# A change to a kernel

A Trainium2 kernel in Tile for eight cores. Each change is traced through the code before it is run; then its result is given, and at the end why.

## The inputs

From the reference program:

~~~python
kernel_name = 'mk_sandwich_d1_jaxref_r8_8ca1ba'
~~~

The reference program's inputs, by name, type and shape, before any split over the cores:

~~~text
L0_attn_x: bfloat16 [32, 256, 128]
L0_attn_A: bfloat16 [128]
L0_attn_B_w: bfloat16 [128, 128]
L0_attn_Wo: bfloat16 [128, 128]
L0_attn_bo: bfloat16 [128]
L0_ffn_gate_w: bfloat16 [8, 128]
L0_ffn_wg: bfloat16 [8, 512, 128]
L0_ffn_wu: bfloat16 [8, 512, 128]
L0_ffn_wd: bfloat16 [8, 128, 512]
~~~

## The kernel

This version passes the check below.

~~~python
from concourse import mybir, bass
from concourse.masks import make_identity
F32 = mybir.dt.float32
BF = mybir.dt.bfloat16
U32 = mybir.dt.uint32
A = mybir.AluOpType
AF = mybir.ActivationFunctionType
P = 128
NB = 4
T = 256
NT = 8
NE = 8
ID = 512
EPS = 1e-5
NEWTON = 3
NEWTON_TOL = 0.03
def input_shard_spec():
    c = ("core_a", "core_b", "hbm")
    return {
        "L0_attn_x": (c, None, None),
        "L0_ffn_wg": (c, None, None),
        "L0_ffn_wu": (c, None, None),
        "L0_ffn_wd": (c, None, None),
    }
def kernel(tc, ins, outs):
    nc = tc.nc
    V, S, G, TE = nc.vector, nc.scalar, nc.gpsimd, nc.tensor
    out = outs[0]
    groups = [list(range(8))]
    import contextlib
    es = contextlib.ExitStack()
    with es:
        cp = es.enter_context(tc.sbuf_pool(name="const", bufs=1))
        wk = es.enter_context(tc.sbuf_pool(name="work", bufs=2))
        dr = es.enter_context(tc.tile_pool(name="dram", bufs=1, space=bass.MemoryType.DRAM))
        ps = es.enter_context(tc.psum_pool(name="ps", bufs=1))
        x = cp.tile([P, NB, 2, P], BF, name="x")
        bw = cp.tile([P, P], BF, name="bw")
        wo = cp.tile([P, P], BF, name="wo")
        gw = cp.tile([NE, P], BF, name="gw")
        a_in = cp.tile([P, 1], BF, name="a_in")
        boc = cp.tile([P, 1], BF, name="boc")
        wgn = cp.tile([P, 4, P], BF, name="wgn")
        wun = cp.tile([P, 4, P], BF, name="wun")
        wdn = cp.tile([P, 4, P], BF, name="wdn")
        borow = cp.tile([1, 144], BF, name="borow")
        xv = ins["L0_attn_x"].rearrange("b (p i) h -> p b i h", i=2)
        nc.sync.dma_start(out=x[:, 0:2], in_=xv[:, 0:2])
        nc.scalar.dma_start(out=a_in[:], in_=ins["L0_attn_A"][:].unsqueeze(1))
        nc.scalar.dma_start(out=bw[:], in_=ins["L0_attn_B_w"][:, :])
        nc.sync.dma_start(out=wgn[:], in_=ins["L0_ffn_wg"][0].rearrange("(c p) h -> p c h", p=P))
        nc.sync.dma_start(out=wun[:], in_=ins["L0_ffn_wu"][0].rearrange("(c p) h -> p c h", p=P))
        nc.sync.dma_start(out=wdn[:], in_=ins["L0_ffn_wd"][0].rearrange("h (c p) -> h c p", p=P))
        nc.sync.dma_start(out=x[:, 2:4], in_=xv[:, 2:4])
        nc.sync.dma_start(out=gw[:], in_=ins["L0_ffn_gate_w"][:, :])
        nc.sync.dma_start(out=wo[:], in_=ins["L0_attn_Wo"][:, :])
        nc.sync.dma_start(out=boc[:], in_=ins["L0_attn_bo"][:].unsqueeze(1))
        nc.sync.dma_start(out=borow[:, 0:P], in_=ins["L0_attn_bo"][:].unsqueeze(0))
        zero1 = cp.tile([P, 1], F32, name="zero1")
        V.memset(zero1[:], 0.0)
        exp_warm = cp.tile([P, 1], F32, name="exp_warm")
        S.activation(exp_warm[:], zero1[:], AF.Exp)
        ones1 = cp.tile([1, P], BF, name="ones1")
        V.memset(ones1[:], 1.0)
        mhalf = cp.tile([P, 2], F32, name="mhalf")
        V.memset(mhalf[:], -0.5)
        half = cp.tile([P, 1], F32, name="half")
        V.memset(half[:], 0.5)
        idf = cp.tile([P, P], F32, name="idf")
        idb = cp.tile([P, P], BF, name="idb")
        make_identity(nc, idf[:])
        iota8 = cp.tile([P, NE], F32, name="iota8")
        G.iota(iota8[:], pattern=[[1, NE]], base=0, channel_multiplier=0, allow_small_or_imprecise_dtypes=True)
        st1 = cp.tile([P, NB, 2, 6], F32, name="st1")
        mv1 = cp.tile([P, NB, 2, 2], F32, name="mv1")
        rs1 = cp.tile([P, NB, 2], F32, name="rs1")
        sd1 = cp.tile([P, NB, 2], F32, name="sd1")
        xn = cp.tile([P, NB, 2, P], F32, name="xn")
        xnT = cp.tile([P, NB, T], F32, name="xnT")
        d = cp.tile([P, 1], F32, name="d")
        rd = cp.tile([P, 1], F32, name="rd")
        af = cp.tile([P, 1], F32, name="af")
        nd = cp.tile([P, 1], F32, name="nd")
        silu_warm = cp.tile([P, 1], F32, name="silu_warm")
        bst = cp.tile([P, 6], F32, name="bst")
        bmv = cp.tile([P, 2], F32, name="bmv")
        bwc = cp.tile([P, P], F32, name="bwc")
        bwT = cp.tile([P, P], F32, name="bwT")
        e1 = cp.tile([P, 4], F32, name="e1")
        gd = cp.tile([P, 1], F32, name="gd")
        def rstd(rs, mv, b):
            V.tensor_scalar(mv[:, b, :, 1], mv[:, b, :, 1], EPS, None, A.add)
            G.tensor_tensor(rs[:, b], mv[:, b, :, 1], mhalf[:], A.pow)
        def ln1_stats(b):
            for i in range(2):
                V.bn_stats(st1[:, b, i, :], x[:, b, i, :])
            for i in range(2):
                V.bn_aggr(mv1[:, b, i, :], st1[:, b, i, :])
            rstd(rs1, mv1, b)
        def ln1(b):
            tp = ps.tile([P, 2, P], F32, name="tp", tag=("gp", "up")[b % 2], bufs=2)
            for i in range(2):
                V.tensor_scalar(xn[:, b, i, :], x[:, b, i, :], rs1[:, b, i : i + 1], None, A.mult)
                TE.transpose(tp[:, i, :], xn[:, b, i, :], idf[:])
            S.copy(xnT[:, b].rearrange("h (p i) -> h i p", i=2), tp[:])
        ln1_stats(0)
        V.tensor_scalar(af[:], a_in[:], 10.0, None, A.min)
        S.activation(d[:], af[:], AF.Exp, scale=-1.0)
        S.activation(rd[:], af[:], AF.Exp)
        S.activation(silu_warm[:], d[:], AF.Silu)
        V.bn_stats(bst[:], bw[:])
        V.tensor_copy(idb[:], idf[:])
        V.bn_aggr(bmv[:], bst[:])
        V.tensor_scalar(bwc[:], bw[:], bmv[:, 0:1], rd[:, 0:1], A.subtract, A.mult)
        trp = ps.tile([P, P], F32, name="trp", tag="up", bufs=2)
        TE.transpose(trp[:], bwc[:], idf[:])
        ln1_stats(1)
        V.tensor_scalar(nd[:], d[:], -1.0, None, A.mult)
        V.tensor_scalar(e1[:, 0:1], d[:], -1.0, 1.0, A.mult, A.add)
        V.tensor_tensor(e1[:, 1:2], e1[:, 0:1], e1[:, 0:1], A.mult)
        V.scalar_tensor_tensor(e1[:, 2:3], bmv[:, 1:2], 256.0, e1[:, 1:2], A.mult, A.add)
        G.tensor_tensor(e1[:, 3:4], e1[:, 2:3], half[:], A.pow)
        ln1(0)
        V.tensor_copy(bwT[:], trp[:])
        ln1(1)
        V.tensor_tensor(gd[:], e1[:, 3:4], e1[:, 0:1], A.subtract)
        V.tensor_scalar(gd[:], gd[:], -0.5, 1.0, A.mult, A.add)
        V.tensor_scalar(gd[:], gd[:], d[:, 0:1], 0.0, A.mult, A.max)
        V.tensor_scalar(gd[:], gd[:], 1.0, None, A.min)
        zh = [ps.tile([P, 2, T], F32, name=f"zh{b}", tag=f"z{b}", bufs=1) for b in range(NB)]
        def bx(b):
            TE.matmul(zh[b][:, 0, :], lhsT=bwT[:], rhs=xnT[:, b], start=True, stop=False, skip_group_check=True)
        wmine = cp.tile([P, 12, P], BF, name="wmine")
        wall = cp.tile([P, NE, 12, P], BF, name="wall")
        def g_weights():
            tq = [None] * 3
            for q, src in enumerate((wgn, wun, wdn)):
                tq[q] = ps.tile([P, 4, P], BF, name="tq", tag=("gp", "up")[q % 2], bufs=2)
                for c in range(4):
                    TE.transpose(tq[q][:, c, :], src[:, c, :], idb[:])
                yield
                (V.tensor_copy if q == 1 else S.copy)(wmine[:, 4 * q : 4 * q + 4, :], tq[q][:])
            yield
            wm2 = wmine[:].rearrange("p a b -> p (a b)")
            wa2 = wall[:].rearrange("p e a b -> p e (a b)")
            with tc.collective(replica_groups=groups, shared_outs=[wa2], sems=1) as cc:
                (recv,) = cc.sems
                inc = cc.remote_dma_broadcast_einops(wa2, wm2, remote_sem=recv, repeat="R p f -> S p R f")
                cc.wait_inc(recv, inc, acquire=[wa2])
        dl = [cp.tile([P, NB, T], BF, name=f"dl{k}") for k in range(NEWTON + 1)]
        def advance(b, dk):
            TE.matmul(zh[b][:, 0, 1:T], lhsT=idb[:], rhs=dk[:, 0 : T - 1], start=False, stop=True, skip_group_check=True)
            TE.matmul(zh[b][:, 1, :], lhsT=idb[:], rhs=dk[:], start=False, stop=True, skip_group_check=True)
        def g_step(b, h, dk):
            f = wk.tile([P, T], F32, name="f", bufs=4)
            S.activation(f[:], zh[b][:, 0, :], AF.Tanh, scale=d[:, 0:1])
            q = wk.tile([P, T], F32, name="q", bufs=4)
            S.activation(q[:], f[:], AF.Square)
            yield
            jj = wk.tile([P, T], F32, name="jj", bufs=4)
            G.tensor_scalar(jj[:], q[:], nd[:, 0:1], d[:, 0:1], A.mult, A.add)
            r = wk.tile([P, T], F32, name="r", bufs=4)
            V.tensor_tensor(r[:], f[:], h, A.subtract)
            yield
            V.tensor_tensor_scan(dk, jj[:], r[:], 0.0, A.mult, A.add)
            yield
        def g_start(b):
            g0 = wk.tile([P, T], F32, name="g0", bufs=4)
            V.tensor_tensor_scan(g0[:], gd[:, 0:1].to_broadcast([P, T]), zh[b][:, 0, :], 0.0, A.mult, A.add)
            yield
            S.activation(dl[0][:, b], g0[:], AF.Tanh, scale=d[:, 0:1])
            yield
            advance(b, dl[0][:, b])
            yield
        def g_newton(b):
            bx(b)
            yield
            yield from g_start(b)
            for k in range(1, NEWTON + 1):
                yield from g_step(b, zh[b][:, 1, :] if k > 1 else dl[0][:, b], dl[k][:, b])
                if k < NEWTON:
                    advance(b, dl[k][:, b])
                    yield
        dmx = cp.tile([P, 2], F32, name="dmx")
        dfl = cp.tile([P, 1], F32, name="dfl")
        flg = cp.tile([1, 1], mybir.dt.int32, name="flg")
        def last_step(g):
            V.tensor_reduce(dmx[:, g : g + 1], dl[NEWTON][:, 2 * g : 2 * g + 2].rearrange("p b t -> p (b t)"), mybir.AxisListType.X, A.max, apply_absolute_value=True)
        def g_check():
            last_step(0)
            yield
            last_step(1)
            yield
            V.tensor_tensor(dfl[:], dmx[:, 0:1], dmx[:, 1:2], A.max)
            V.tensor_scalar(dfl[:], dfl[:], NEWTON_TOL, None, A.is_gt)
            yield
            fp = ps.tile([1, 1], F32, name="fp", tag="z2", bufs=1)
            TE.matmul(fp[:], lhsT=dfl[:], rhs=half[:], start=True, stop=True)
            yield
            V.tensor_scalar(flg[:], fp[:], 2.0, None, A.mult)
        def more_newton():
            for b in range(NB):
                zh[b] = ps.tile([P, 2, T], F32, name=f"zx{b}", tag=("gp", "up")[b % 2], bufs=2)
                bx(b)
            for b in range(NB):
                serial(g_start(b))
            with tc.For_i(0, T, 1):
                for b in range(NB):
                    serial(g_step(b, zh[b][:, 1, :], dl[0][:, b]))
                    advance(b, dl[0][:, b])
            for b in range(NB):
                hs = wk.tile([P, T], F32, name="hs", bufs=1)
                V.tensor_copy(hs[:], zh[b][:, 1, :])
                for k in range(NEWTON + 1):
                    V.tensor_copy(dl[k][:, b], hs[:])
                    if k < NEWTON:
                        V.tensor_tensor(hs[:], hs[:], dl[k][:, b], A.subtract)
        gst = cp.tile([NE, 6], F32, name="gst")
        gmv = cp.tile([NE, 2], F32, name="gmv")
        gwc = cp.tile([NE, P], F32, name="gwc")
        gwT = cp.tile([P, NE], F32, name="gwT")
        wof = cp.tile([P, P], F32, name="wof")
        bof = cp.tile([P, 1], F32, name="bof")
        wog = cp.tile([P, 144], BF, name="wog")
        def g_gate():
            V.bn_stats(gst[:], gw[:])
            V.bn_aggr(gmv[:], gst[:])
            V.tensor_scalar(gwc[:], gw[:], gmv[:, 0:1], None, A.subtract)
            G.tensor_copy(wof[:], wo[:])
            G.tensor_copy(bof[:], boc[:])
            yield
            gt = ps.tile([P, NE], F32, name="gt", tag="up", bufs=2)
            TE.transpose(gt[:], gwc[:], idf[0:NE, 0:NE])
            wt = ps.tile([P, P], BF, name="wt", tag="gp", bufs=2)
            TE.transpose(wt[:], wo[:], idb[:])
            yield
            S.copy(gwT[:], gt[:])
            S.copy(wog[:, 0:P], wt[:])
            yield
            pg = ps.tile([P, 2, NE], F32, name="pg", tag="up", bufs=2)
            TE.matmul(pg[:, 0, :], lhsT=wof[:], rhs=gwT[:], start=True, stop=True)
            TE.matmul(pg[0:1, 1, :], lhsT=bof[:], rhs=gwT[:], start=True, stop=True)
            yield
            S.copy(wog[:, P : P + NE], pg[:, 0, :])
            S.copy(borow[:, P : P + NE], pg[0:1, 1, :])
            yield
            V.tensor_tensor(wog[:, P + NE :], pg[:, 0, :], wog[:, P : P + NE], A.subtract)
            V.tensor_tensor(borow[:, P + NE :], pg[0:1, 1, :], borow[:, P : P + NE], A.subtract)
        lxs = cp.tile([P, NB, 2, NE], F32, name="lxs")
        def g_lx(bs):
            lx = ps.tile([P, 2, 2, NE], F32, name="lx", tag="gp", bufs=2)
            for j, b in enumerate(bs):
                for i in range(2):
                    TE.matmul(lx[:, j, i, :], lhsT=xnT[:, b, i::2], rhs=gwT[:], start=True, stop=True)
                G.tensor_tensor(sd1[:, b], mv1[:, b, :, 1], rs1[:, b], A.mult)
                yield
            sl = slice(bs[0], bs[0] + 2)
            V.tensor_tensor(lxs[:, sl], lx[:], sd1[:, sl].unsqueeze(3).to_broadcast([P, 2, 2, NE]), A.mult)
        def g_ln1(b):
            for i in range(2):
                V.bn_stats(st1[:, b, i, :], x[:, b, i, :])
                yield
            for i in range(2):
                V.bn_aggr(mv1[:, b, i, :], st1[:, b, i, :])
            rstd(rs1, mv1, b)
            yield
            yield
            tp = ps.tile([P, 2, P], F32, name="tp", tag=("gp", "up")[b % 2], bufs=2)
            for i in range(2):
                V.tensor_scalar(xn[:, b, i, :], x[:, b, i, :], rs1[:, b, i : i + 1], None, A.mult)
            yield
            for i in range(2):
                TE.transpose(tp[:, i, :], xn[:, b, i, :], idf[:])
            yield
            S.copy(xnT[:, b].rearrange("h (p i) -> h i p", i=2), tp[:])
            yield
        x1 = cp.tile([P, NB, 2, P], F32, name="x1")
        xr = cp.tile([P, NB, 2, P], F32, name="xr")
        cst = cp.tile([P, NB, 2], F32, name="cst")
        st2 = cp.tile([P, NB, 2, 6], F32, name="st2")
        mv2 = cp.tile([P, NB, 2, 2], F32, name="mv2")
        rs2 = cp.tile([P, NB, 2], F32, name="rs2")
        st3 = cp.tile([P, NB, 2, 6], F32, name="st3")
        mv3 = cp.tile([P, NB, 2, 2], F32, name="mv3")
        rs3 = cp.tile([P, NB, 2], F32, name="rs3")
        nm3 = cp.tile([P, NB, 2], F32, name="nm3")
        xm = cp.tile([P, NB, 2, P], BF, name="xm")
        xmb = cp.tile([P, NB, T], BF, name="xmb")
        la = cp.tile([P, NB, 2, 2, NE], F32, name="la")
        lg = cp.tile([P, NB, 2, NE], F32, name="lg")
        v8 = cp.tile([P, NB, 2, 8], F32, name="v8")
        i8 = cp.tile([P, NB, 2, 8], U32, name="i8")
        p1 = cp.tile([P, NB, 2], F32, name="p1")
        pw = cp.tile([P, NB, 2, 2], F32, name="pw")
        wa = cp.tile([P, NB, 2, NE], F32, name="wa")
        wb = cp.tile([P, NB, 2, NE], F32, name="wb")
        wts = cp.tile([P, NB, 2 * NE], BF, name="wts")
        wtT = cp.tile([2 * NE, NB, P], BF, name="wtT")
        wdr = [dr.tile([NE, 2, P], BF, name=f"wdr{b}") for b in range(NB)]
        wbc = cp.tile([P, NB, NE, T], BF, name="wbc")
        xw = cp.tile([P, NB, NE, T], BF, name="xw")
        aps = [None] * NB
        def g_proj(b, tag):
            ap = aps[b] = ps.tile([P, 2, 256], F32, name="ap", tag=tag, bufs=2 if tag in ("gp", "up") else 1)
            for i in range(2):
                TE.matmul(ap[:, i, 0:144], lhsT=ones1[:], rhs=borow[:], start=i == 0, stop=False, skip_group_check=True)
            for k in range(NEWTON):
                for i in range(2):
                    TE.matmul(ap[:, i, 0:144], lhsT=dl[k][:, b, i::2], rhs=wog[:], start=False, stop=False, skip_group_check=True)
            yield
        def g_mid(b, tag):
            ap = aps[b]
            for i in range(2):
                TE.matmul(ap[:, i, 0:144], lhsT=dl[NEWTON][:, b, i::2], rhs=wog[:], start=False, stop=True, skip_group_check=True)
            yield
            for i in range(2):
                V.bn_stats(st2[:, b, i, :], ap[:, i, 0:P])
            for i in range(2):
                V.bn_aggr(mv2[:, b, i, :], st2[:, b, i, :])
            rstd(rs2, mv2, b)
            yield
            yield
            for i in range(2):
                V.scalar_tensor_tensor(x1[:, b, i, :], ap[:, i, 0:P], rs2[:, b, i : i + 1], x[:, b, i, :], A.mult, A.add)
            for i in range(2):
                V.bn_stats(st3[:, b, i, :], x1[:, b, i, :])
            for i in range(2):
                V.bn_aggr(mv3[:, b, i, :], st3[:, b, i, :])
            rstd(rs3, mv3, b)
            yield
            V.tensor_tensor(la[:, b].rearrange("p i a e -> p i (a e)"), ap[:, :, P:144], rs2[:, b].unsqueeze(2).to_broadcast([P, 2, 2 * NE]), A.mult)
            V.tensor_tensor(lg[:, b], la[:, b, :, 0, :], la[:, b, :, 1, :], A.add)
            V.tensor_tensor(lg[:, b], lg[:, b], lxs[:, b], A.add)
            V.scalar_tensor_tensor(cst[:, b], mv2[:, b, :, 0], -1.0, rs2[:, b], A.mult, A.mult)
            for i in range(2):
                V.max(v8[:, b, i, :], lg[:, b, i, :])
            yield
            V.scalar_tensor_tensor(nm3[:, b], mv3[:, b, :, 0], -1.0, rs3[:, b], A.mult, A.mult)
            for i in range(2):
                S.activation(xm[:, b, i, :], x1[:, b, i, :], AF.Identity, scale=rs3[:, b, i : i + 1], bias=nm3[:, b, i : i + 1])
            for i in range(2):
                V.max_index(i8[:, b, i, :], v8[:, b, i, :], lg[:, b, i, :])
            io = iota8[:].unsqueeze(1).to_broadcast([P, 2, NE])
            V.tensor_tensor(wa[:, b], io, i8[:, b, :, 0:1].to_broadcast([P, 2, NE]), A.is_equal)
            V.tensor_tensor(wb[:, b], io, i8[:, b, :, 1:2].to_broadcast([P, 2, NE]), A.is_equal)
            G.tensor_tensor(p1[:, b], v8[:, b, :, 0], v8[:, b, :, 1], A.subtract)
            G.tensor_tensor(p1[:, b], p1[:, b], rs3[:, b], A.mult)
            S.activation(p1[:, b], p1[:, b], AF.Tanh, scale=0.5)
            yield
            tp = ps.tile([P, 2, P], BF, name="trx", tag=tag, bufs=2 if tag in ("gp", "up") else 1)
            for i in range(2):
                TE.transpose(tp[:, i, :], xm[:, b, i, :], idb[:])
            G.tensor_scalar(pw[:, b, 0, :], p1[:, b], 0.5, 0.5, A.mult, A.add)
            G.tensor_scalar(pw[:, b, 1, :], p1[:, b], -0.5, 0.5, A.mult, A.add)
            G.tensor_tensor(wa[:, b], wa[:, b], pw[:, b, 0, :].unsqueeze(2).to_broadcast([P, 2, NE]), A.mult)
            G.tensor_tensor(wb[:, b], wb[:, b], pw[:, b, 1, :].unsqueeze(2).to_broadcast([P, 2, NE]), A.mult)
            G.tensor_tensor(wts[:, b].rearrange("p (e i) -> p i e", i=2), wa[:, b], wb[:, b], A.add)
            yield
            V.tensor_copy(xmb[:, b].rearrange("h (i p) -> h i p", i=2), tp[:])
            yield
            tw = ps.tile([2 * NE, P], BF, name="tw", tag=tag, bufs=2 if tag in ("gp", "up") else 1)
            TE.transpose(tw[:], wts[:, b], idb[:])
            yield
            V.tensor_copy(wtT[:, b], tw[:])
            nc.sync.dma_start(out=wdr[b][:].rearrange("e i p -> (e i) p"), in_=wtT[:, b])
            nc.sync.dma_start(out=wbc[:, b].rearrange("p e t -> p (e t)"), in_=wdr[b][:].rearrange("e i p -> (e i p)").partition_broadcast(P))
            yield
        def g_route(b):
            for c in range(4):
                sl = slice(2 * c, 2 * c + 2)
                eng = V if b == 0 and c in (0, 2) else G
                eng.tensor_tensor(xw[:, b, sl], wbc[:, b, sl], xmb[:, b].unsqueeze(1).to_broadcast([P, 2, T]), A.mult)
                yield
            for i in range(2):
                G.tensor_scalar(xr[:, b, i, :], x1[:, b, i, :], cst[:, b, i : i + 1], None, A.add)
        st4 = cp.tile([P, NB, 2, 6], F32, name="st4")
        mv4 = cp.tile([P, NB, 2, 2], F32, name="mv4")
        rs4 = cp.tile([P, NB, 2], F32, name="rs4")
        nm4 = cp.tile([P, NB, 2], F32, name="nm4")
        of = cp.tile([P, NB, 2, P], F32, name="of")
        o = cp.tile([P, NB, 2, P], BF, name="o")
        every = [cp.tile([P, 8, 2 * P], BF, name=f"every{b}") for b in range(NB)]
        of_ = out.rearrange("(r b) (p i) h -> b p r (i h)", b=NB, i=2)
        y = [None] * NB
        sgr = [cp.tile([P, 2, T], BF, name=f"sg{i}") for i in range(16)]
        hdr = [cp.tile([P, 2, T], BF, name=f"hd{i}") for i in range(4)]
        def gate(s):
            b, e, c = s // 16, s // 2 % 8, s % 2
            gp = ps.tile([P, 2, T], F32, name="gp", tag="gp", bufs=2)
            for j in range(2):
                TE.matmul(gp[:, j, :], lhsT=wall[:, e, 2 * c + j, :], rhs=xmb[:, b], start=True, stop=True)
            S.activation(sgr[s % 16][:], gp[:], AF.Silu)
        def up(s):
            b, e, c = s // 16, s // 2 % 8, s % 2
            up = ps.tile([P, 2, T], F32, name="up", tag="up", bufs=2)
            for j in range(2):
                TE.matmul(up[:, j, :], lhsT=wall[:, e, 4 + 2 * c + j, :], rhs=xw[:, b, e], start=True, stop=True)
            if s % 3 == 1:
                ub = wk.tile([P, 2, T], BF, name="ub", bufs=4)
                S.copy(ub[:], up[:])
                V.tensor_tensor(hdr[s % 4][:], ub[:], sgr[s % 16][:], A.mult)
            else:
                V.tensor_tensor(hdr[s % 4][:], up[:], sgr[s % 16][:], A.mult)
        def down(s):
            b, n, e, c = s // 16, s % 16, s // 2 % 8, s % 2
            if y[b] is None:
                y[b] = ps.tile([P, 2, P], F32, name=f"y{b}", tag=f"z{b}", bufs=1)
            for j in range(2):
                for i in range(2):
                    TE.matmul(y[b][:, i, :], lhsT=hdr[s % 4][:, j, i * P : (i + 1) * P], rhs=wall[:, e, 8 + 2 * c + j, :], start=n == 0 and j == 0 and i == 0, stop=n == 15 and j == 1, skip_group_check=True)
        LEAD, LAG, STEPS = 10, 2, 64
        def moe(t):
            if 0 <= t + LEAD < STEPS:
                gate(t + LEAD)
            if 0 <= t < STEPS:
                up(t)
            if 0 <= t - LAG < STEPS:
                down(t - LAG)
        def g_finish(b):
            for i in range(2):
                V.bn_stats(st4[:, b, i, :], y[b][:, i, :])
            for i in range(2):
                V.bn_aggr(mv4[:, b, i, :], st4[:, b, i, :])
            rstd(rs4, mv4, b)
            yield
            V.scalar_tensor_tensor(nm4[:, b], mv4[:, b, :, 0], -1.0, rs4[:, b], A.mult, A.mult)
            S.activation(of[:, b, 0, :], y[b][:, 0, :], AF.Identity, scale=rs4[:, b, 0:1], bias=nm4[:, b, 0:1])
            V.scalar_tensor_tensor(of[:, b, 1, :], y[b][:, 1, :], rs4[:, b, 1:2], xr[:, b, 1, :], A.mult, A.add)
            V.tensor_scalar(o[:, b, 1, :], of[:, b, 1, :], nm4[:, b, 1:2], None, A.add)
            V.tensor_tensor(o[:, b, 0, :], of[:, b, 0, :], xr[:, b, 0, :], A.add)
            yield
            with tc.collective(replica_groups=groups, shared_outs=[every[b][:]], sems=1) as cc:
                (recv,) = cc.sems
                inc = cc.remote_dma_broadcast_einops(every[b][:], o[:, b].rearrange("p i h -> p (i h)"), remote_sem=recv, repeat="R p f -> S p R f")
                cc.wait_inc(recv, inc, acquire=[every[b][:]])
            nc.sync.dma_start(out=of_[b, :, 0:4], in_=every[b][:, 0:4])
            (nc.scalar if b == NB - 1 else nc.sync).dma_start(out=of_[b, :, 4:8], in_=every[b][:, 4:8])
        def serial(*gens):
            for g in gens:
                for _ in g:
                    pass
        def chain(*gens):
            for g in gens:
                yield from g
        def idle(n):
            for _ in range(n):
                yield
        live = []
        def tick():
            for g in list(live):
                if next(g, live) is live:
                    live.remove(g)
        def lane(b, aptag):
            yield from g_newton(b)
        with tc.manual_schedule():
            n0, n1 = g_newton(0), g_newton(1)
            live += [n0, n1, g_weights()]
            for _ in range(7):
                tick()
            live.append(chain(g_gate(), g_lx((0, 1)), g_ln1(2), g_ln1(3), g_lx((2, 3))))
            while n0 in live or n1 in live:
                tick()
            serial(g_proj(0, "gp"), g_proj(1, "up"))
            m0, m1 = g_mid(0, "gp"), g_mid(1, "up")
            live[:0] = [m0, m1]
            while m0 in live or m1 in live:
                tick()
            while live:
                tick()
            n2, n3 = g_newton(2), g_newton(3)
            live += [chain(idle(3), g_route(0)), chain(idle(9), g_route(1))]
            live += [chain(n2, g_proj(2, "z2"), g_mid(2, "z2"), idle(7), g_route(2)), chain(idle(2), n3, g_proj(3, "z3"), g_mid(3, "z3"), g_check(), idle(5), g_route(3))]
            CUT = 26
            for t in range(-LEAD, STEPS + LAG):
                if t == CUT:
                    while live:
                        tick()
                    fv = nc.values_load(flg[0:1, 0:1], engines=[mybir.EngineType.PE, mybir.EngineType.Activation, mybir.EngineType.DVE, mybir.EngineType.Pool, mybir.EngineType.SP], min_val=0, max_val=P)
                    with tc.If(fv != 0):
                        more_newton()
                        for b in range(NB):
                            serial(g_proj(b, "gp"), g_mid(b, "gp"), g_route(b))
                        for u in range(-LEAD, CUT):
                            moe(u)
                    live.append(g_finish(0))
                moe(t)
                if t == 35:
                    live.append(g_finish(1))
                if t == 51:
                    live.append(g_finish(2))
                tick()
            serial(g_finish(3))
~~~

## The check

Each version is built for the chip and then run in the instruction-level simulator with its race detector on. The run must end, and the outputs must be finite and agree with the reference within bounds. A version can fail by a data race, a semaphore race, a deadlock, NaN or inf, wrong values, a read of memory that it has not written, or a refusal by the build. The simulator fills memory that was never written with NaN and refuses most reads of bytes that still belong to an earlier tile. Tile gives a tile its slot at its first write; tiles of one tag take their slots in the order in which the code first writes them, while other ready work may be reordered; a deadlock over slots is found when the kernel is built.

## Change 1, to the kernel above

~~~diff
--- before.py
+++ after.py
@@ -45,7 +45,8 @@
         wdn = cp.tile([P, 4, P], BF, name="wdn")
         borow = cp.tile([1, 144], BF, name="borow")
         xv = ins["L0_attn_x"].rearrange("b (p i) h -> p b i h", i=2)
-        nc.sync.dma_start(out=x[:, 0:2], in_=xv[:, 0:2])
+        nc.sync.dma_start(out=x[:, 0], in_=xv[:, 0])
+        nc.sync.dma_start(out=x[:, 1], in_=xv[:, 1])
         nc.scalar.dma_start(out=a_in[:], in_=ins["L0_attn_A"][:].unsqueeze(1))
         nc.scalar.dma_start(out=bw[:], in_=ins["L0_attn_B_w"][:, :])
         nc.sync.dma_start(out=wgn[:], in_=ins["L0_ffn_wg"][0].rearrange("(c p) h -> p c h", p=P))
@@ -108,21 +109,21 @@
         S.activation(d[:], af[:], AF.Exp, scale=-1.0)
         S.activation(rd[:], af[:], AF.Exp)
         S.activation(silu_warm[:], d[:], AF.Silu)
+        ln1_stats(1)
         V.bn_stats(bst[:], bw[:])
-        V.tensor_copy(idb[:], idf[:])
         V.bn_aggr(bmv[:], bst[:])
         V.tensor_scalar(bwc[:], bw[:], bmv[:, 0:1], rd[:, 0:1], A.subtract, A.mult)
         trp = ps.tile([P, P], F32, name="trp", tag="up", bufs=2)
         TE.transpose(trp[:], bwc[:], idf[:])
-        ln1_stats(1)
+        ln1(0)
+        V.tensor_scalar(e1[:, 0:1], d[:], -1.0, 1.0, A.mult, A.add)
+        V.tensor_copy(bwT[:], trp[:])
+        V.tensor_tensor(e1[:, 1:2], e1[:, 0:1], e1[:, 0:1], A.mult)
         V.tensor_scalar(nd[:], d[:], -1.0, None, A.mult)
-        V.tensor_scalar(e1[:, 0:1], d[:], -1.0, 1.0, A.mult, A.add)
-        V.tensor_tensor(e1[:, 1:2], e1[:, 0:1], e1[:, 0:1], A.mult)
         V.scalar_tensor_tensor(e1[:, 2:3], bmv[:, 1:2], 256.0, e1[:, 1:2], A.mult, A.add)
         G.tensor_tensor(e1[:, 3:4], e1[:, 2:3], half[:], A.pow)
-        ln1(0)
-        V.tensor_copy(bwT[:], trp[:])
         ln1(1)
+        V.tensor_copy(idb[:], idf[:])
         V.tensor_tensor(gd[:], e1[:, 3:4], e1[:, 0:1], A.subtract)
         V.tensor_scalar(gd[:], gd[:], -0.5, 1.0, A.mult, A.add)
         V.tensor_scalar(gd[:], gd[:], d[:, 0:1], 0.0, A.mult, A.max)
@@ -130,6 +131,7 @@
         zh = [ps.tile([P, 2, T], F32, name=f"zh{b}", tag=f"z{b}", bufs=1) for b in range(NB)]
         def bx(b):
             TE.matmul(zh[b][:, 0, :], lhsT=bwT[:], rhs=xnT[:, b], start=True, stop=False, skip_group_check=True)
+        have = {("xnT", 0), ("xnT", 1)}
         wmine = cp.tile([P, 12, P], BF, name="wmine")
         wall = cp.tile([P, NE, 12, P], BF, name="wall")
         def g_weights():
@@ -158,7 +160,10 @@
             S.activation(q[:], f[:], AF.Square)
             yield
             jj = wk.tile([P, T], F32, name="jj", bufs=4)
-            G.tensor_scalar(jj[:], q[:], nd[:, 0:1], d[:, 0:1], A.mult, A.add)
+            if b == 0:
+                S.activation(jj[:], q[:], AF.Identity, scale=nd[:, 0:1], bias=d[:, 0:1])
+            else:
+                G.tensor_scalar(jj[:], q[:], nd[:, 0:1], d[:, 0:1], A.mult, A.add)
             r = wk.tile([P, T], F32, name="r", bufs=4)
             V.tensor_tensor(r[:], f[:], h, A.subtract)
             yield
@@ -172,15 +177,23 @@
             yield
             advance(b, dl[0][:, b])
             yield
-        def g_newton(b):
+        def wait(key):
+            while key not in have:
+                yield
+        def g_newton(b, tag):
+            yield from wait(("xnT", b))
             bx(b)
             yield
             yield from g_start(b)
-            for k in range(1, NEWTON + 1):
+            for k in range(1, NEWTON):
                 yield from g_step(b, zh[b][:, 1, :] if k > 1 else dl[0][:, b], dl[k][:, b])
-                if k < NEWTON:
-                    advance(b, dl[k][:, b])
-                    yield
+                advance(b, dl[k][:, b])
+                yield
+            last = g_step(b, zh[b][:, 1, :], dl[NEWTON][:, b])
+            yield next(last)
+            yield from wait("wog")
+            proj(b, tag)
+            yield from last
         dmx = cp.tile([P, 2], F32, name="dmx")
         dfl = cp.tile([P, 1], F32, name="dfl")
         flg = cp.tile([1, 1], mybir.dt.int32, name="flg")
@@ -246,6 +259,7 @@
             yield
             V.tensor_tensor(wog[:, P + NE :], pg[:, 0, :], wog[:, P : P + NE], A.subtract)
             V.tensor_tensor(borow[:, P + NE :], pg[0:1, 1, :], borow[:, P : P + NE], A.subtract)
+            have.add("wog")
         lxs = cp.tile([P, NB, 2, NE], F32, name="lxs")
         def g_lx(bs):
             lx = ps.tile([P, 2, 2, NE], F32, name="lx", tag="gp", bufs=2)
@@ -255,6 +269,7 @@
                 G.tensor_tensor(sd1[:, b], mv1[:, b, :, 1], rs1[:, b], A.mult)
                 yield
             sl = slice(bs[0], bs[0] + 2)
+            have.update(("lxs", b) for b in bs)
             V.tensor_tensor(lxs[:, sl], lx[:], sd1[:, sl].unsqueeze(3).to_broadcast([P, 2, 2, NE]), A.mult)
         def g_ln1(b):
             for i in range(2):
@@ -273,6 +288,7 @@
                 TE.transpose(tp[:, i, :], xn[:, b, i, :], idf[:])
             yield
             S.copy(xnT[:, b].rearrange("h (p i) -> h i p", i=2), tp[:])
+            have.add(("xnT", b))
             yield
         x1 = cp.tile([P, NB, 2, P], F32, name="x1")
         xr = cp.tile([P, NB, 2, P], F32, name="xr")
@@ -300,63 +316,72 @@
         wbc = cp.tile([P, NB, NE, T], BF, name="wbc")
         xw = cp.tile([P, NB, NE, T], BF, name="xw")
         aps = [None] * NB
-        def g_proj(b, tag):
+        def proj(b, tag):
             ap = aps[b] = ps.tile([P, 2, 256], F32, name="ap", tag=tag, bufs=2 if tag in ("gp", "up") else 1)
             for i in range(2):
                 TE.matmul(ap[:, i, 0:144], lhsT=ones1[:], rhs=borow[:], start=i == 0, stop=False, skip_group_check=True)
             for k in range(NEWTON):
                 for i in range(2):
                     TE.matmul(ap[:, i, 0:144], lhsT=dl[k][:, b, i::2], rhs=wog[:], start=False, stop=False, skip_group_check=True)
-            yield
+        cov = cp.tile([P, NB, 2], F32, name="cov")
+        wv = cp.tile([P, NB, 2], F32, name="wv")
+        m3 = cp.tile([P, NB, 2], F32, name="m3")
+        vx1 = cp.tile([P, NB, 2], F32, name="vx1")
+        junk = cp.tile([P, P], BF, name="junk")
         def g_mid(b, tag):
             ap = aps[b]
             for i in range(2):
                 TE.matmul(ap[:, i, 0:144], lhsT=dl[NEWTON][:, b, i::2], rhs=wog[:], start=False, stop=True, skip_group_check=True)
+            G.tensor_scalar(vx1[:, b], mv1[:, b, :, 1], 1.0, None, A.add)
             yield
             for i in range(2):
                 V.bn_stats(st2[:, b, i, :], ap[:, i, 0:P])
             for i in range(2):
                 V.bn_aggr(mv2[:, b, i, :], st2[:, b, i, :])
             rstd(rs2, mv2, b)
-            yield
-            yield
+            for i in range(2):
+                V.scalar_tensor_tensor(junk[:], x[:, b, i, :], mv1[:, b, i, 0:1], ap[:, i, 0:P], A.subtract, A.mult, accum_out=cov[:, b, i : i + 1])
+            yield
+            V.scalar_tensor_tensor(wv[:, b], rs2[:, b], -0.5 * P * EPS, cov[:, b], A.mult, A.add)
+            V.scalar_tensor_tensor(wv[:, b], wv[:, b], 2.0 / P, rs2[:, b], A.mult, A.mult)
+            V.tensor_tensor(wv[:, b], wv[:, b], vx1[:, b], A.add)
+            V.tensor_scalar(wv[:, b], wv[:, b], EPS, None, A.max)
+            G.tensor_tensor(rs3[:, b], wv[:, b], mhalf[:], A.pow)
             for i in range(2):
                 V.scalar_tensor_tensor(x1[:, b, i, :], ap[:, i, 0:P], rs2[:, b, i : i + 1], x[:, b, i, :], A.mult, A.add)
-            for i in range(2):
-                V.bn_stats(st3[:, b, i, :], x1[:, b, i, :])
-            for i in range(2):
-                V.bn_aggr(mv3[:, b, i, :], st3[:, b, i, :])
-            rstd(rs3, mv3, b)
-            yield
+            V.scalar_tensor_tensor(cst[:, b], mv2[:, b, :, 0], -1.0, rs2[:, b], A.mult, A.mult)
             V.tensor_tensor(la[:, b].rearrange("p i a e -> p i (a e)"), ap[:, :, P:144], rs2[:, b].unsqueeze(2).to_broadcast([P, 2, 2 * NE]), A.mult)
+            V.tensor_tensor(m3[:, b], cst[:, b], mv1[:, b, :, 0], A.subtract)
+            yield
+            V.tensor_tensor(nm3[:, b], m3[:, b], rs3[:, b], A.mult)
+            for i in range(2):
+                S.activation(xm[:, b, i, :], x1[:, b, i, :], AF.Identity, scale=rs3[:, b, i : i + 1], bias=nm3[:, b, i : i + 1])
+            yield from wait(("lxs", b))
             V.tensor_tensor(lg[:, b], la[:, b, :, 0, :], la[:, b, :, 1, :], A.add)
             V.tensor_tensor(lg[:, b], lg[:, b], lxs[:, b], A.add)
-            V.scalar_tensor_tensor(cst[:, b], mv2[:, b, :, 0], -1.0, rs2[:, b], A.mult, A.mult)
             for i in range(2):
                 V.max(v8[:, b, i, :], lg[:, b, i, :])
-            yield
-            V.scalar_tensor_tensor(nm3[:, b], mv3[:, b, :, 0], -1.0, rs3[:, b], A.mult, A.mult)
-            for i in range(2):
-                S.activation(xm[:, b, i, :], x1[:, b, i, :], AF.Identity, scale=rs3[:, b, i : i + 1], bias=nm3[:, b, i : i + 1])
             for i in range(2):
                 V.max_index(i8[:, b, i, :], v8[:, b, i, :], lg[:, b, i, :])
+            G.tensor_tensor(p1[:, b], v8[:, b, :, 0], v8[:, b, :, 1], A.subtract)
+            G.tensor_tensor(p1[:, b], p1[:, b], rs3[:, b], A.mult)
+            yield
+            tp = ps.tile([P, 2, P], BF, name="trx", tag=tag, bufs=2 if tag in ("gp", "up") else 1)
+            for i in range(2):
+                TE.transpose(tp[:, i, :], xm[:, b, i, :], idb[:])
             io = iota8[:].unsqueeze(1).to_broadcast([P, 2, NE])
             V.tensor_tensor(wa[:, b], io, i8[:, b, :, 0:1].to_broadcast([P, 2, NE]), A.is_equal)
             V.tensor_tensor(wb[:, b], io, i8[:, b, :, 1:2].to_broadcast([P, 2, NE]), A.is_equal)
-            G.tensor_tensor(p1[:, b], v8[:, b, :, 0], v8[:, b, :, 1], A.subtract)
-            G.tensor_tensor(p1[:, b], p1[:, b], rs3[:, b], A.mult)
             S.activation(p1[:, b], p1[:, b], AF.Tanh, scale=0.5)
             yield
-            tp = ps.tile([P, 2, P], BF, name="trx", tag=tag, bufs=2 if tag in ("gp", "up") else 1)
-            for i in range(2):
-                TE.transpose(tp[:, i, :], xm[:, b, i, :], idb[:])
+            V.tensor_copy(xmb[:, b].rearrange("h (i p) -> h i p", i=2), tp[:])
+            have.add(("xmb", b))
             G.tensor_scalar(pw[:, b, 0, :], p1[:, b], 0.5, 0.5, A.mult, A.add)
             G.tensor_scalar(pw[:, b, 1, :], p1[:, b], -0.5, 0.5, A.mult, A.add)
             G.tensor_tensor(wa[:, b], wa[:, b], pw[:, b, 0, :].unsqueeze(2).to_broadcast([P, 2, NE]), A.mult)
             G.tensor_tensor(wb[:, b], wb[:, b], pw[:, b, 1, :].unsqueeze(2).to_broadcast([P, 2, NE]), A.mult)
             G.tensor_tensor(wts[:, b].rearrange("p (e i) -> p i e", i=2), wa[:, b], wb[:, b], A.add)
             yield
-            V.tensor_copy(xmb[:, b].rearrange("h (i p) -> h i p", i=2), tp[:])
             yield
             tw = ps.tile([2 * NE, P], BF, name="tw", tag=tag, bufs=2 if tag in ("gp", "up") else 1)
             TE.transpose(tw[:], wts[:, b], idb[:])
@@ -369,6 +394,7 @@
             for c in range(4):
                 sl = slice(2 * c, 2 * c + 2)
                 eng = V if b == 0 and c in (0, 2) else G
+                have.add(("xw", b, c))
                 eng.tensor_tensor(xw[:, b, sl], wbc[:, b, sl], xmb[:, b].unsqueeze(1).to_broadcast([P, 2, T]), A.mult)
                 yield
             for i in range(2):
@@ -386,12 +412,14 @@
         hdr = [cp.tile([P, 2, T], BF, name=f"hd{i}") for i in range(4)]
         def gate(s):
             b, e, c = s // 16, s // 2 % 8, s % 2
+            need(("xmb", b))
             gp = ps.tile([P, 2, T], F32, name="gp", tag="gp", bufs=2)
             for j in range(2):
                 TE.matmul(gp[:, j, :], lhsT=wall[:, e, 2 * c + j, :], rhs=xmb[:, b], start=True, stop=True)
             S.activation(sgr[s % 16][:], gp[:], AF.Silu)
         def up(s):
             b, e, c = s // 16, s // 2 % 8, s % 2
+            need(("xw", b, e // 2))
             up = ps.tile([P, 2, T], F32, name="up", tag="up", bufs=2)
             for j in range(2):
                 TE.matmul(up[:, j, :], lhsT=wall[:, e, 4 + 2 * c + j, :], rhs=xw[:, b, e], start=True, stop=True)
@@ -450,43 +478,50 @@
             for g in list(live):
                 if next(g, live) is live:
                     live.remove(g)
-        def lane(b, aptag):
-            yield from g_newton(b)
+        def need(key):
+            while key not in have:
+                tick()
+        def until(*gens):
+            while any(g in live for g in gens):
+                tick()
         with tc.manual_schedule():
-            n0, n1 = g_newton(0), g_newton(1)
+            n0, n1 = g_newton(0, "gp"), chain(idle(2), g_newton(1, "up"))
             live += [n0, n1, g_weights()]
-            for _ in range(7):
+            for _ in range(4):
                 tick()
             live.append(chain(g_gate(), g_lx((0, 1)), g_ln1(2), g_ln1(3), g_lx((2, 3))))
-            while n0 in live or n1 in live:
-                tick()
-            serial(g_proj(0, "gp"), g_proj(1, "up"))
-            m0, m1 = g_mid(0, "gp"), g_mid(1, "up")
-            live[:0] = [m0, m1]
-            while m0 in live or m1 in live:
-                tick()
-            while live:
-                tick()
-            n2, n3 = g_newton(2), g_newton(3)
-            live += [chain(idle(3), g_route(0)), chain(idle(9), g_route(1))]
-            live += [chain(n2, g_proj(2, "z2"), g_mid(2, "z2"), idle(7), g_route(2)), chain(idle(2), n3, g_proj(3, "z3"), g_mid(3, "z3"), g_check(), idle(5), g_route(3))]
-            CUT = 26
+            until(n0)
+            m0 = g_mid(0, "gp")
+            live.insert(0, m0)
+            tick()
+            live.append(chain(g_newton(2, "z2"), g_mid(2, "z2"), idle(7), g_route(2)))
+            until(n1)
+            tick()
+            m1 = g_mid(1, "up")
+            live.insert(1, m1)
+            live.append(chain(g_newton(3, "z3"), g_mid(3, "z3"), g_check(), idle(5), g_route(3)))
+            until(m0)
+            live.append(chain(idle(8), g_route(0)))
+            until(m1)
+            live.append(chain(idle(9), g_route(1)))
+            cut = False
             for t in range(-LEAD, STEPS + LAG):
-                if t == CUT:
-                    while live:
-                        tick()
+                if t >= 18 and not cut and not live:
+                    cut = True
                     fv = nc.values_load(flg[0:1, 0:1], engines=[mybir.EngineType.PE, mybir.EngineType.Activation, mybir.EngineType.DVE, mybir.EngineType.Pool, mybir.EngineType.SP], min_val=0, max_val=P)
                     with tc.If(fv != 0):
                         more_newton()
                         for b in range(NB):
-                            serial(g_proj(b, "gp"), g_mid(b, "gp"), g_route(b))
-                        for u in range(-LEAD, CUT):
+                            proj(b, "gp")
+                            serial(g_mid(b, "gp"), g_route(b))
+                        for u in range(-LEAD, t):
                             moe(u)
-                    live.append(g_finish(0))
+                    for b in range(t - LAG, 0, -16):
+                        pass
+                    ended = [b for b in range(NB) if 16 * b + 15 < t - LAG]
+                    live += [g_finish(b) for b in ended]
                 moe(t)
-                if t == 35:
-                    live.append(g_finish(1))
-                if t == 51:
-                    live.append(g_finish(2))
+                if cut and t > 18 and (t - LAG) % 16 == 15 and t < STEPS + LAG - 1:
+                    live.append(g_finish((t - LAG) // 16))
                 tick()
             serial(g_finish(3))
~~~

### Trace

1. Hunks in order.
- The x load is split into batches 0 and 1.
- The prologue is reordered: `ln1_stats(1)` moves up, `idb` moves later.
- A Python set `have` is added.
- `jj` for b == 0 moves from G to S.
- `g_newton` takes a tag, waits on `have`, and calls `proj` inside its last step (tags gp, up, z2, z3).
- `have` is filled in `g_gate`, `g_lx`, `g_ln1`, `g_mid` and `g_route`.
- `g_mid` derives rs3 from a covariance (new `cov`, `wv`, `m3`, `vx1`, `junk`) instead of `bn_stats` on x1.
- `gate` and `up` call `need`.
- The driver overlaps the lanes, and the flag cut moves from t == 26 to the first t >= 18 with empty `live`.

2. Prologue. `idb` is written after `ln1(1)`. Its first readers are `g_weights` and `advance`, both in the scheduled block. `bwT` is copied from `trp` before `bx`. The "up" tag gets `trp`, then `tp` of batch 1, in two slots. `e1[:, 0:1]` precedes `e1[:, 1:2]`, and `nd` precedes every `jj`. The two x DMAs cover exactly the old range.

3. `jj` on S: `scale=nd[:, 0:1], bias=d[:, 0:1]` with Identity gives nd*q + d, the G result. All operands are in SBUF. The Trainium skill's ScalarE page gives func(scale * in + bias), with scale and bias allowed per partition.

4. Can a Python wait spin for ever? Keys: `xnT` 0 and 1 are preset; 2 and 3 come from `g_ln1`; "wog" from `g_gate`; `lxs` from `g_lx`; `xmb` from `g_mid`; `xw` from `g_route`. The chain producing wog, lxs and xnT waits on no key. `have.update` for lxs precedes its V write, but no yield separates them, so the write is issued before any consumer resumes. The same holds for `xw`. Both `need` loops tick generators that are live: routes 0 and 1 are appended before the moe loop, and routes 2 and 3 end their lanes.

5. Tick count. n0 does bx at 1, g0 at 2, tanh at 3, advance at 4, steps at 5-7, advance at 8, steps at 9-11, advance at 12, f at 13, `proj` at 14, scan at 15, and ends at 16. The gate chain starts at tick 5 and adds "wog" at 10, so lane 0's projection follows the writing of wog and borow. n1 runs two ticks later.

6. Does "gp" (two slots) overfill? ap0 lives from tick 14 to the `la` read at about 19. The lx tile lives over 10-12, and `tp` of batch 2 is written at 17 and read at 18: two live at most. At about 25-28 the tiles are lane 0's `tw` and the second lx: two again. Could "up" overfill? ap1 lives over 16-22. `tp` of batch 3 is written near 24, beside lane 1's `trx`: two. Gates start only after `until(m1)`, and each `gp` is read by S immediately. Neither tag needs a third slot.

7. Lane 2 and tag "z2" with bufs=1. `proj(2, "z2")` is issued after `next(last)`, which has issued only the tanh and square. The resumed step still contains `V.tensor_tensor(r[:], f[:], h, A.subtract)`, where h is `zh[b][:, 1, :]`, in the very slot that ap wants. Is that overwrite or deadlock? The first ap matmul must wait for zh's release, and that release depends on all of zh's readers, r included, so there is no overwrite. For a deadlock r must need something behind the stalled matmul. r needs f (S, already issued) and zh (PE, earlier advance). Between proj and r the code has only `jj` on G. TensorE waits for VectorE, and VectorE waits for nothing that TensorE still holds back. Other ready work may be scheduled while a tile waits for its slot, so r can go first. Lane 3 with "z3" has the same shape. No cycle appears, though a builder that placed everything strictly in code order would object here.

8. Later z2 users: ap's last read is `la`, issued before `trx`; `trx` is read by the xmb copy before `tw`; `fp` of `g_check` comes some ten ticks after lane 2's `tw`; then y[2]. Each earlier reader is issued ahead of the next first write.

9. Covariance. x1 = rs2*ap + x, so var(x1) = rs2^2 var(ap) + var(x) + 2 rs2 cov/P. `rstd` has added EPS to mv2 and mv1, so rs2^2 var(ap) = 1 - EPS rs2^2. The code forms (cov - 0.5 P EPS rs2) * (2/P) * rs2 = 2 rs2 cov/P - EPS rs2^2, then adds `vx1` = var(x) + EPS + 1. The total is var(x1) + EPS, as before. The clamp with `A.max` keeps the power finite. For the mean: m3 = -m2 rs2 - m1 and nm3 = m3 * rs3, as required.

10. Legality. The new `scalar_tensor_tensor` has one PSUM input (ap); x, the scalar and the outputs are in SBUF. The Trainium skill's PSUM page allows VectorE at most one tensor input from PSUM. `cov` is F32, so the sum is not stored in bf16; `junk` is never read and is rewritten on one engine. G touches only SBUF in `vx1` and `rs3`. `cov` has no memset. The accumulator output is taken as a fresh row sum, though its initial state is not printed. The new tiles take a few hundred bytes per partition.

11. `g_mid` order: `rs3`, `m3` and `x1` are written before `nm3` and `xm`; `v8` before `max_index` and `p1`; `i8` before `wa` and `wb`; `pw` before `wts`; `xmb` before its key is added. mv1 for batches 2 and 3 comes from `g_ln1`, which precedes `xnT`.

12. The cut. `live` empties at roughly t = 27, after `g_check` and route 3, so `flg` is written before `values_load`. At t = 27, `ended` tests 16b + 15 < 25 and yields [0]. t = 33 has (31) % 16 == 15 and appends 1; t = 49 appends 2; 65 is excluded and batch 3 is finished by `serial`. At a boundary such as cut t = 33, `ended` holds only 0, and batch 1 is appended after `moe(33)`; no batch is lost or doubled. Inside the If, `range(-LEAD, t)` repeats exactly the moe work already issued, with all keys present. Names `proj`, `need` and `junk` are bound before any call.

13. Work pool: f, q, jj and r have four slots. At most three lanes hold them together, and `wait("wog")` never blocks long, so no slot cycle forms.

14. Weighing: no certain fault was found. The riskiest access is ap's first write in z2/z3 issued ahead of the last read of zh; it is closed by `V.tensor_tensor(r[:], f[:], h, A.subtract)` depending on nothing behind that matmul, and by zh's release waiting for it. If this reading of slot handling is wrong, a build deadlock is the likely failure. The forecast is a pass.

Verdict before the run: it passes the check (chance of passing: 66 in 100).

### Result

The version passed the check.

## Why change 1 passed

A near version read memory that it had not written, or went out of bounds:

~~~text
concourse.bass_interp.WorkerFailure: Worker process crashed during simulation: 1 (exit code 1), 2 (exit code 1), 3 (exit code 1), 4 (exit code 1), 5 (exit code 1), 6 (exit code 1), 7 (exit code 1), 8 (exit code 1)
Worker 1 raised RuntimeError: Attempt to read data for sbuf tensor xnT_150 (id: 29) accessed memory that's uninitialized
(The other workers' errors are in this exception's `raised`, and on stderr.)
~~~

From that version to this one:

~~~diff
--- before.py
+++ after.py
@@ -132,4 +132,5 @@
         def bx(b):
             TE.matmul(zh[b][:, 0, :], lhsT=bwT[:], rhs=xnT[:, b], start=True, stop=False, skip_group_check=True)
+        have = {("xnT", 0), ("xnT", 1)}
         wmine = cp.tile([P, 12, P], BF, name="wmine")
         wall = cp.tile([P, NE, 12, P], BF, name="wall")
@@ -177,5 +178,9 @@
             advance(b, dl[0][:, b])
             yield
+        def wait(key):
+            while key not in have:
+                yield
         def g_newton(b, tag):
+            yield from wait(("xnT", b))
             bx(b)
             yield
@@ -187,4 +192,5 @@
             last = g_step(b, zh[b][:, 1, :], dl[NEWTON][:, b])
             yield next(last)
+            yield from wait("wog")
             proj(b, tag)
             yield from last
@@ -254,4 +260,5 @@
             V.tensor_tensor(wog[:, P + NE :], pg[:, 0, :], wog[:, P : P + NE], A.subtract)
             V.tensor_tensor(borow[:, P + NE :], pg[0:1, 1, :], borow[:, P : P + NE], A.subtract)
+            have.add("wog")
         lxs = cp.tile([P, NB, 2, NE], F32, name="lxs")
         def g_lx(bs):
@@ -263,4 +270,5 @@
                 yield
             sl = slice(bs[0], bs[0] + 2)
+            have.update(("lxs", b) for b in bs)
             V.tensor_tensor(lxs[:, sl], lx[:], sd1[:, sl].unsqueeze(3).to_broadcast([P, 2, 2, NE]), A.mult)
         def g_ln1(b):
@@ -281,4 +289,5 @@
             yield
             S.copy(xnT[:, b].rearrange("h (p i) -> h i p", i=2), tp[:])
+            have.add(("xnT", b))
             yield
         x1 = cp.tile([P, NB, 2, P], F32, name="x1")
@@ -308,5 +317,4 @@
         xw = cp.tile([P, NB, NE, T], BF, name="xw")
         aps = [None] * NB
-        have = set()
         def proj(b, tag):
             ap = aps[b] = ps.tile([P, 2, 256], F32, name="ap", tag=tag, bufs=2 if tag in ("gp", "up") else 1)
@@ -349,4 +357,5 @@
             for i in range(2):
                 S.activation(xm[:, b, i, :], x1[:, b, i, :], AF.Identity, scale=rs3[:, b, i : i + 1], bias=nm3[:, b, i : i + 1])
+            yield from wait(("lxs", b))
             V.tensor_tensor(lg[:, b], la[:, b, :, 0, :], la[:, b, :, 1, :], A.add)
             V.tensor_tensor(lg[:, b], lg[:, b], lxs[:, b], A.add)
~~~

The riskiest point is the first `xnT` read of the late lanes. `xnT[:, b]` is written by `S.copy` in `g_ln1(b)`, while lanes 2 and 3 now start before that chain has drained. A Tile read depends only on writes that the code issued earlier, so a `bx(b)` issued ahead of the copy reads unwritten bytes.

Counting ticks in the printed driver, n0 ends at 16 and lane 2 first runs at 18. In that tick the chain stands earlier in `live` and issues batch 2's copy first. n1 ends at 18 and lane 3 first runs at 20, but batch 3's copy comes at 25. `yield from wait(("xnT", b))` holds lane 3 through ticks 20 to 24, and `have.add(("xnT", b))` releases it at 25, after the copy has been issued. `have = {("xnT", 0), ("xnT", 1)}` covers the batches that `ln1` does in the prologue.

The near version lacks these lines, and its message names `xnT_150` as uninitialized. The message gives no batch; by the count only batch 3 is read ahead of its copy, since without the wait `bx(3)` is issued at tick 20.

In the kernel before the change, `while live:` drained the chain before `n2, n3` were created. The rule that decides the case comes from the code and the message.

On a chip. No chip run of this version is shown, and a pass in the simulator leaves that open.

The trace in hindsight. The forecast was right. Step 4 comes closest: the wog, lxs and xnT keys cannot stall, since the chain that produces them waits on none. No step asks whether a lane would read `xnT` too early; lane 3, at tick 20 against a copy at 25, goes uncounted.

Step 6, "lane 0's `tw` and the second lx: two again", is false: `tw` spans 24-25, lx 26-28, so they do not overlap.

Step 12, "`live` empties at roughly t = 27", is false: lane 3 starts at 25, `flg` is written at 53, route 3 ends at 62, which is t = 22, so the cut comes at t = 23. `ended` then tests 16b + 15 < 21 and is still [0].

Step 7 guessed at slot handling and step 10 at the accumulator's start; the build settles that no slot deadlock forms, and the pass settles the accumulator's start for the simulator only.

To carry over. When Python generators are overlapped so that a consumer lane starts before its producer chain has drained, count ticks and list positions for each first read, and find the line that holds the reader until the write has been issued.
